# A change to a kernel

A Trainium2 kernel in raw Bass. Each change is traced through the code before it is run; then its result is given, and at the end why.

## The inputs

The reference program's inputs, by name, type and shape:

~~~text
x: float32 [16, 128, 512]
ctx_2048: float32 [16, 128, 512]
L0_xattn_w: float32 [512]
L0_xattn_u: float32 [512]
L0_ffn_gate_w: float32 [8, 512]
L0_ffn_expert_gate_w: float32 [8, 256, 512]
L0_ffn_expert_up_w: float32 [8, 256, 512]
L0_ffn_expert_down_w: float32 [8, 512, 256]
L0_ffn_shared_gate_w: float32 [1024, 512]
L0_ffn_shared_up_w: float32 [1024, 512]
L0_ffn_shared_down_w: float32 [512, 1024]
L0_ffn_shared_expert_gate_w: float32 [1, 512]
~~~

## The kernel

This version passes the check below. Parts that the changes do not touch are left out, as marked.

~~~python
from contextlib import ExitStack
import concourse.bass as bass
from concourse import mybir
F32, F16, I32, U32 = mybir.dt.float32, mybir.dt.float16, mybir.dt.int32, mybir.dt.uint32
ALU, ACT, AX = mybir.AluOpType, mybir.ActivationFunctionType, mybir.AxisListType
ds = bass.ds
P = 128
B, T, H = 16, 128, 512
E, IE, IS, TOPK = 8, 256, 1024, 2
HC = H // P
IC = IE // P
SU = IS // IE
# ... lines 13 to 19 stand in the diff
XS = 1024.0
EPS = 1e-5
# ... lines 22 to 25 left out
WKV0 = E * UW
SH0 = WKV0 + 4 * 2 * H
# ... lines 28 to 36 stand in the diff
def span(ap, start, n):
    return ap[:, start:start + n] if isinstance(start, int) else ap[:, ds(start, n)]
def rows(dram, t):
    return dram[t * P:(t + 1) * P, :] if isinstance(t, int) else dram[ds(t * P, P), :]
# ... lines 41 to 48 stand in the diff
        turn(i, j=i - LAG, se=i - LAG, he=i - (LAG + 1), le=i - (LAG + 2))
    turn(LAG + E - 1, j=E - 1, he=E - 2, le=E - 3)
    turn(LAG + E, j=E, le=E - 2)
    with eng.Fori(LAG + E + 1, B - 2) as i:
        turn(i, j=i - LAG)
# ... lines 54 to 62 left out
def build(nc, x, ctx_t, wu, wr, wgu, wd, out):
    ctx = ExitStack()
    with ctx:
        def sb(name, shape, dt=F32):
            return ctx.enter_context(nc.sbuf_tensor(name, shape, dt))
        def bank(name):
# ... lines 69 to 80 stand in the diff
        hb = [sb(f"hb{i}", [P, IE]) for i in range(2)]
        hx = [sb(f"hx{i}", [P, 2 * IE], F16) for i in range(2)]
        junk = sb("junk", [P, GUW // 2], mybir.dt.bfloat16)
        ident, ones, tri = sb("ident", [P, P]), sb("ones", [P, P]), sb("tri", [P, P])
# ... lines 85 to 88 left out
        ssq, ssqe = sb("ssq", [P, 2 * SU]), sb("ssqe", [P, 4])
        scw, scf, sci = sb("scw", [P, 2]), sb("scf", [P, 10]), sb("sci", [P, 9], I32)
# ... lines 91 to 117 stand in the diff
        HT, DN = bank("HT"), bank("DN")
        small_ld, x_ld, c_ld, e_ld = sems("small_ld x_ld c_ld e_ld")
        sh_ld, sh_lo = sems("sh_ld0 sh_ld1 sh_ld2 sh_ld3"), sems("sh_lo0 sh_lo1 sh_lo2 sh_lo3")
        xn_st, out_st, added = sems("xn_st out_st added")
        consts, tables, tables_act = sems("consts tables tables_act")
        stat1, agg1, norm1, k_rdy, k_t, kp1, exps, v1, v2 = sems(
            "stat1 agg1 norm1 k_rdy k_t kp1 exps v1 v2")
        scans, nd, rcp, ymul, y_rdy, y_t, x1_rdy, stat2, agg2, norm2 = sems(
            "scans nd rcp ymul y_rdy y_t x1_rdy stat2 agg2 norm2")
        xn_rdy, xn_t, x_hi, x_lo, logits, lg_rdy, gate_tanh, top, gated = sems(
            "xn_rdy xn_t x_hi x_lo logits lg_rdy gate_tanh top gated")
# ... lines 129 to 136 stand in the diff
        def wkv(t, r, n=1):
            if isinstance(t, int):
                return wall[:, WKV0 + ((t % 2) * 4 + r) * H:WKV0 + ((t % 2) * 4 + r + n) * H]
            return wall[:, ds((t % 2) * (4 * H) + (WKV0 + r * H), n * H)]
        def wkv_chunk(t, r, c):
            off = WKV0 + r * H + c * T
            if isinstance(t, int):
                return wall[:, (t % 2) * 4 * H + off:(t % 2) * 4 * H + off + T]
            return wall[:, ds((t % 2) * (4 * H) + off, T)]
# ... lines 146 to 152 stand in the diff
            return wall16[:, 2 * base + off:2 * base + off + n] if isinstance(base, int) \
                else wall16[:, ds(base * 2 + off, n)]
        def gate_up(base, lo, c, n=1):
            return split(base, lo * GUW + c * 2 * IE, n * 2 * IE)
        def down(base, lo, c, n=1):
# ... lines 158 to 162 left out
        def plain(eng):
            eng.sem_inc(waited, 1)
        block = ctx.enter_context(nc.Block())
        @block.sync
        def _(sp):
            def load_x(t):
                wait_from(sp, out_st, (t - (NB - 1)) * 16)
                plain(sp)
                wait_from(sp, x_ld, t * 16)
                plain(sp)
                sp.dma_start(xrow(t), rows(x, t)).then_inc(x_ld, 16)
            def load_ctx(t):
                wait_from(sp, y_rdy, t - 1)
                plain(sp)
                wait_from(sp, c_ld, t * 16)
                plain(sp)
                sp.dma_start(part(cb, t), rows(ctx_t, t)).then_inc(c_ld, 16)
# ... lines 180 to 186 stand in the diff
                wait_from(sp, out_st, j * 16)
                plain(sp)
                sp.dma_start(rows(out, j), xrow(j)).then_inc(out_st, 16)
            def load_expert(e):
                base = (e + 1) * UW
                wait_from(sp, e_ld, e * 32)
                plain(sp)
                if not (isinstance(e, int) and e < 2):
                    for s in range(SU):
                        sp.wait_ge(sh_lo[s], 1)
                src = (wgu[e], wd[e]) if isinstance(e, int) else tuple(
                    w[ds(e, 1), :, :].rearrange("a p n -> (a p) n") for w in (wgu, wd))
                sp.dma_start(span(wall, base, GUW), src[0]).then_inc(e_ld, 16)
                sp.dma_start(span(wall, base + GUW, DW), src[1]).then_inc(e_ld, 16)
            sp.dma_start(wu_sb[:], wu).then_inc(small_ld, 16)
# ... lines 202 to 211 stand in the diff
                sp.dma_start(span(wall, (4 + s) * UW + GUW, DW), wd[E + s]).then_inc(sh_ld[s], 16)
# ... lines 213 to 221 stand in the diff
                if se is not None and not (isinstance(se, int) and se < 2):
                    load_expert(se)
                if not is_first:
# ... lines 225 to 241 stand in the diff
        @block.gpsimd
# ... lines 243 to 251 stand in the diff
            link(pool.memset(ones[:], 1.0))
            link(pool.memset(ident[:], 0.0))
            link(pool.affine_select(out=ident[:], in_=ident[:], compare_op=ALU.not_equal, fill=1.0,
                                    base=0, pattern=[[-1, P]], channel_multiplier=1))
            link(pool.affine_select(out=tri[:], in_=ones[:], compare_op=ALU.is_gt, fill=0.0,
# ... lines 257 to 268 stand in the diff
                pool.wait_ge(stats_rdy, t + 1)
                wait_from(pool, used, t)
                plain(pool)
                nc.gpsimd.tensor_scalar(nrm[:, k, 0:1], mv[:, k, 1:2], EPS, None, ALU.add).then_inc(steps, 1)
                nc.gpsimd.tensor_scalar(nrm[:, k, 1:2], mv[:, k, 0:1], -1.0, None, ALU.mult).then_inc(steps, 1)
# ... lines 274 to 276 left out
                nc.gpsimd.tensor_tensor(nrm[:, k, 3:4], nrm[:, k, 1:2], nrm[:, k, 2:3], ALU.mult).then_inc(steps, 1)
            def second_product(t):
                pool.wait_ge(c_ld, t * 16 + 16)
                pool.wait_ge(exps, t + 1)
                nc.gpsimd.tensor_tensor(wkv(t, 3), wkv(t, 2), part(cb, t), ALU.mult).then_inc(v2, 1)
            def expert_lo(e, k):
# ... lines 283 to 289 left out
                ins = nc.gpsimd.tensor_tensor(lo, span(wall, raw, GUW // 2), hi, ALU.subtract)
                if k == 2:
                    ins.then_inc(w_lo, 1)
            def scales(k, row):
                base = 0 if isinstance(k, int) and k == 0 else k * SCALE_STEPS + 1
                TS, n = nc.gpsimd.tensor_scalar, 0
                def step(ins, wait=True):
                    nonlocal n
                    n += 1
                    ins.then_inc(scale_step, 1)
                    if wait:
                        pool.wait_ge(scale_step, base + n)
                        plain(pool)
# ... lines 303 to 314 left out
                step(TS(sci[:, 4:9], scf[:, 4:9], float(1 << 23), None, ALU.mult))
# ... lines 316 to 325 stand in the diff
                    norm(i + 1, 0, agg1, norm1, k_rdy)
                second_product(i)
                if le is not None:
                    for k in range(3):
# ... lines 330 to 348 stand in the diff
                    pool.wait_ge(gather[r], (j - r) // GATHERS * 16)
# ... lines 350 to 356 stand in the diff
                pool.indirect_dma_start(xg[r], None, xn_dram, bass.IndirectOffsetOnAxis(ap=idx[r][:, 0:1], axis=0)
                                        ).then_inc(gather[r], 16)
            def add_rows(j, r):
                wait_from(pool, added, j * 16)
                plain(pool)
                pool.tensor_copy(adx[r][:], span(idsi, j, 1)).then_inc(adx_rdy, 1)
# ... lines 363 to 366 left out
                pool.indirect_dma_start(out, bass.IndirectOffsetOnAxis(ap=adx[r][:, 0:1], axis=0), ye[r], None,
                                        compute_op=ALU.add).then_inc(added, 16)
# ... lines 369 to 384 left out
        def _(act):
# ... lines 386 to 390 left out
            nc.scalar.activation(wkvc[:, 6, :], wkvc[:, 5, :], ACT.Exp).then_inc(tables_act, 1)
# ... lines 392 to 399 left out
            def second_norm(t):
                act.wait_ge(norm2, (t + 1) * NORM_STEPS)
# ... lines 402 to 408 stand in the diff
            def both_exps(t):
# ... lines 410 to 414 left out
                nc.scalar.activation(wkv(t, 0), wkv(t, 1), ACT.Exp).then_inc(exps, 1)
            def act_hi(t):
                act.wait_ge(xn_t, t + 1)
                if not isinstance(t, int) or t >= NX:
                    act.wait_ge(gu, (t - NX + 1) * SU)
# ... lines 420 to 459 left out
            def expert_piece(e, k):
# ... lines 461 to 470 left out
                else:
                    act.wait_ge(w_hi, e * 3 + (2 * SU + 2 + k - 3))
                    plain(act)
                    nc.scalar.activation(raw, raw, ACT.Copy, scale=scale(e, S_GU if k < 5 else S_D)).then_inc(w_ws, 1)
            first_norm(0)
# ... lines 476 to 482 stand in the diff
                    if se is not None:
# ... lines 484 to 520 left out
                piece(4)
# ... lines 522 to 529 stand in the diff
                n = SU * j
                unit_hi(n - 1, 1)
                for u in range(SU):
                    unit_tanh(n + u, u % 2, SHARED)
                    beside(u)
                    if u < SU - 1:
                        unit_hi(n + u, u % 2)
            def last_of_mix(u):
# ... lines 538 to 545 left out
                        expert_square(E - 1, k)
# ... lines 547 to 555 stand in the diff
            def gathered_hi(j, r):
                act.wait_ge(g_t, j + 1)
                wait_from(act, gu, N_EXP + j - 1)
                nc.scalar.activation(xe[r][:, 0:H], XT[:], ACT.Copy, scale=XS).then_inc(g_hi, 1)
            def expert_unit(j, r, ahead=True):
                e = act.value_load(span(eidi[0:1, :], j, 1), min_val=0, max_val=E - 1)
                if ahead:
                    gathered_hi(j + 1, 1 - r)
                unit_hi(N_EXP + j - 1, (N_EXP + 1 + r) % 2)
                unit_tanh(N_EXP + j, (N_EXP + r) % 2, e)
            act.wait_ge(rt_pos, 2)
# ... lines 567 to 575 left out
        def _(pe):
# ... lines 577 to 592 left out
            def router(t, sums_before=None):
                pe.wait_ge(x_lo, t + 1)
                if isinstance(t, int) and t == 0:
                    pe.wait_ge(wr_lo, 1)
                wait_from(pe, lg_rdy, t)
                if sums_before is not None:
                    pe.wait_ge(sq_red, sums_before)
                for m in range(3 * HC):
                    c, (xp, wp) = m // 3, HI_LO[m % 3]
                    ins = nc.tensor.matmul(LG[:, 0:RN], span(xt, (t % NX) * (2 * H) + (xp * H + c * P), P),
                                           wr_hl[:, wp, c * RN:(c + 1) * RN], start=m == 0, stop=m == 3 * HC - 1)
                ins.then_inc(logits, 1)
            def sum_squares(k, squares, routed):
                pe.wait_ge(sq, squares)
                wait_from(pe, lg_rdy, routed)
                wait_from(pe, sq_red, k)
                if isinstance(k, int) and k == 1:
                    nc.tensor.matmul(LG[:, 0:2 * SU], ones[:], ssq[:], start=True, stop=True).then_inc(sq_sum, 1)
# ... lines 611 to 616 stand in the diff
                    ins = nc.tensor.matmul(GU[par][:], lhs(xp, c), gate_up(base, wp, c), start=m == 0,
# ... lines 618 to 632 left out
            def unit(n, par, lhs, base, before, between=None):
# ... lines 634 to 642 left out
                products(par, lhs, base, 6, 3 * HC).then_inc(gu, 1)
            def shared_down(j, u):
                return sh_base(u), u == 0, u == SU - 1, j
            def shared_units(j, beside=lambda u: None):
                lhs = lambda xp, c: span(xt, (j % NX) * (2 * H) + (xp * H + c * P), P)
                for u in range(SU):
                    if isinstance(j, int) and j == 0:
                        pe.wait_ge(sh_lo[u], 1)
                    if u >= 2:
                        before = shared_down(j, u - 2)
                    else:
                        before = None if isinstance(j, int) and j == 0 else shared_down(j - 1, SU - 2 + u)
                    unit(SU * j + u, u % 2, lhs, sh_base(u), before)
                    beside(u)
# ... lines 657 to 669 stand in the diff
                        sum_squares(1, 2 * SU + 1, 0)
# ... lines 671 to 679 stand in the diff
                    if not is_last:
                        keys_t(i + 1)
                    y_back(i)
# ... lines 683 to 708 stand in the diff
                wait_from(pe, g_lo, j)
# ... lines 710 to 712 left out
            def expert_unit(j, r, ahead=True):
                base = expert_of(j)
                if isinstance(j, int) and j < 2:
                    before = shared_down(B - 1, SU - 2 + j)
                else:
                    before = (expert_of(j - 2), True, True, j + (B - 2))
                pe.wait_ge(g_lo, j + 1)
                unit(N_EXP + j, r % 2, lambda xp, c: xe[r % 2][:, xp * H + c * P:xp * H + (c + 1) * P], base, before,
                     (lambda: gathered_t(j + 1, (r + 1) % GATHERS)) if ahead else None)
# ... lines 722 to 736 left out
        def _(dve):
            TT, STT = nc.vector.tensor_tensor, nc.vector.scalar_tensor_tensor
# ... lines 739 to 752 left out
            def add_now(t):
# ... lines 754 to 756 left out
                TT(now, now, before, ALU.add).then_inc(nd, 1)
# ... lines 758 to 763 left out
            def quotient(t):
# ... lines 765 to 771 stand in the diff
                                        ALU.mult).then_inc(y_rdy, 1)
# ... lines 773 to 787 left out
            def act_lo(t):
                dve.wait_ge(x_hi, t + 1)
                STT(xt_row(t, 1), XT[:], XS, xt_row(t, 0), ALU.mult, ALU.subtract).then_inc(x_lo, 1)
            def top2_gate(t):
                dve.wait_ge(lg_rdy, t + 1)
                plain(dve)
                nc.vector.max(mx8[:], lgt[:, 0:E]).then_inc(top, 1)
                dve.wait_ge(top, t * TOP_STEPS + 1)
                plain(dve)
                nc.vector.max_index(ix8[:], mx8[:], lgt[:, 0:E]).then_inc(top, 1)
# ... lines 798 to 808 stand in the diff
                    plain(dve)
# ... lines 810 to 816 left out
                ins.then_inc(sq_red, 1)
                dve.wait_ge(sq_red, k + 1)
                TS = nc.vector.tensor_scalar
                TS(sci[:, 0:2], scw[:].bitcast(I32), 23, None, ALU.logical_shift_right).then_inc(exponents, 1)
# ... lines 821 to 824 left out
            def shared_lo(s):
                raw, base = (4 + s) * UW, sh_base(s)
                dve.wait_ge(w_hi, 2 * s + 3)
                STT(gate_up(base, 1, 0, HC), span(wall, raw, GUW), scale(SHARED, S_GU), gate_up(base, 0, 0, HC),
                    ALU.mult, ALU.subtract)
                STT(down(base, 1, 0, IC), span(wall, raw + GUW, DW), scale(SHARED, S_D), down(base, 0, 0, IC),
                    ALU.mult, ALU.subtract).then_inc(sh_lo[s], 1)
            def last_expert_lo():
                e = E - 1
                dve.wait_ge(w_hi, 2 * SU + 1 + 3 * E)
                STT(gate_up(e * UW, 1, 0, HC), span(wall, (e + 1) * UW, GUW), scale(e, S_GU),
                    gate_up(e * UW, 0, 0, HC), ALU.mult, ALU.subtract)
                STT(down(e * UW, 1, 0, IC), span(wall, (e + 1) * UW + GUW, DW), scale(e, S_D),
                    down(e * UW, 0, 0, IC), ALU.mult, ALU.subtract).then_inc(w_lo, 1)
# ... lines 839 to 858 left out
            link = Link(dve, tables)
# ... lines 860 to 875 left out
            read_sums(0)
# ... lines 877 to 883 stand in the diff
                keys(i)
                if not is_first:
# ... lines 886 to 892 stand in the diff
                scan_e(i)
# ... lines 894 to 917 left out
                if not (isinstance(i, int) and i < 2):
# ... lines 919 to 927 stand in the diff
                hidden_lo(n - 1, 1)
                for u in range(SU):
                    hidden(n + u, u % 2, SHARED)
                    if u == 1:
                        accumulate(j - 1)
                    beside(u)
                    if u < SU - 1:
                        hidden_lo(n + u, u % 2)
# ... lines 936 to 1003 stand in the diff
                STT(xe[r][:, H:2 * H], XT[:], XS, xe[r][:, 0:H], ALU.mult, ALU.subtract).then_inc(g_lo, 1)
            def expert_rows(j, r):
                e = dve.value_load(span(eidi[0:1, :], j, 1), min_val=0, max_val=E - 1)
                if isinstance(j, int) and j < 2:
# ... lines 1008 to 1021 stand in the diff
                    expert_rows(j - 2, r)
# ... lines 1023 to 1034 stand in the diff
def kernel(**inputs):
    import numpy as np
# ... lines 1037 to 1063 left out
~~~

## The check

Each version is built for the chip and then run in the instruction-level simulator with its race detector on. The run must end, and the outputs must be finite and agree with the reference within bounds. A version can fail by a data race, a semaphore race, a deadlock, NaN or inf, wrong values, a read of memory that it has not written, or a refusal by the build. The simulator fills memory that was never written with NaN and refuses most reads of bytes that still belong to an earlier tile. The race detector takes semaphore waits and drains, with what follows from them, as order. Queue order serves between TensorE's matmuls and transposes, except in the row-tile case below; on another engine it does not order a compute instruction's write after an earlier compute instruction's read, whatever the distance. It also counts as data races, when nothing orders them, two engines on one PSUM bank and 32-partition quadrant, reads included; two matmuls from different row tiles of one tiling mode into one bank and quadrant; and two Pool instructions in which different Q7 cores both read or both write the same 16 partitions, the cores being counted from each operand's start partition. A wait on an engine's compute instruction covers its earlier compute instructions. Most reads of SBUF or PSUM bytes last written under another tensor's name are refused, padding included.

## Change 1, to the kernel above

~~~diff
--- before.py
+++ after.py
@@ -13,7 +13,7 @@
 NSLOT = (TOPK * B * T + E * (P - 1)) // P
 GUW, DW = HC * 2 * IE, IC * H
 UW = GUW + DW
-LAG = 3
+LAG = 2
 NX = LAG + 1
 NB = 6
 SPLIT0 = 1
@@ -28,9 +28,11 @@
 N_EXP = SU * B
 GATHERS = 4
 PADS = B * T
+LISTS = E * B
+XW = H + E
 TOP_STEPS, GATE_STEPS, NORM_STEPS, SCALE_STEPS = 5, 1, 4, 10
 CONSTS, WKVC = 17, 6
-RT_EXP, RT_MASK = 2, 5
+LIST_STEPS, ZEROS, PROBS = 4, 5, 4
 def wait_from(eng, sem, value):
     if not (isinstance(value, int) and value <= 0):
         eng.wait_ge(sem, value)
@@ -41,8 +43,7 @@
 def turns(eng, turn):
     for i in range(SPLIT0):
         turn(i)
-    turn(SPLIT0, shared_split=0)
-    turn(SPLIT0 + 1, shared_split=2)
+    turn(SPLIT0, shared_split=True)
     turn(LAG, j=0, se=0)
     turn(LAG + 1, j=1, se=1, he=0)
     with eng.Fori(LAG + 2, LAG + E - 1) as i:
@@ -69,12 +70,13 @@
             return ctx.enter_context(nc.psum_tensor(name, [P, 512], F32))
         def sems(names):
             return [ctx.enter_context(nc.semaphore(n)) for n in names.split()]
-        xn_dram = nc.dram_tensor("xn_rows", (B * T + P, H), F32).ap()
-        ids_dram = nc.dram_tensor("slots", (NSLOT * P, 2), I32).ap()
+        xn_dram = nc.dram_tensor("xn_rows", (B * T + P, XW), F32).ap()
+        ids_dram = nc.dram_tensor("lists", ((LISTS + 1) * P, 1), I32).ap()
+        ids_tiles = ids_dram.rearrange("(r p) a -> r (p a)", p=P)
         wall = sb("wall", [P, SH0 + SU * UW])
         wall16 = wall[:, :].bitcast(F16)
         xt = sb("xt", [P, NX * 2 * H], F16)
-        xb, cb = sb("xb", [P, NB * H]), sb("cb", [P, 2 * H])
+        xb, cb = sb("xb", [P, NB * XW]), sb("cb", [P, 2 * H])
         kb, yb, xnb = sb("kb", [P, H]), sb("yb", [P, H]), sb("xnb", [P, H])
         growth, decay = sb("growth", [P, HC * T]), sb("decay", [P, HC * T])
         th = [sb(f"th{i}", [P, IE]) for i in range(2)]
@@ -91,27 +93,26 @@
         scl = sb("scl", [P, (E + 2) * 5])
         lgt, mx8, ix8 = sb("lgt", [P, RN]), sb("mx8", [P, 8]), sb("ix8", [P, 8], U32)
         sg = sb("sg", [P, 1])
-        lga, mxa, ixa = sb("lga", [P, B * E]), sb("mxa", [P, B * TOPK]), sb("ixa", [P, B * TOPK])
+        lga, mxa, chosen = sb("lga", [P, B * E]), sb("mxa", [P, B]), sb("chosen", [P, TOPK])
         gate = sb("gate", [P, B])
-        posi, pairs = sb("posi", [P, TOPK, B], I32), sb("pairs", [P, TOPK, B, 2], I32)
+        ones2, mask, pos2 = sb("ones2", [P, TOPK, E]), sb("mask", [P, E]), sb("pos2", [P, TOPK, E])
+        starts, counts, pos = sb("starts", [P, E]), sb("counts", [P, E]), sb("pos", [P, E])
+        posi, toki, listi = sb("posi", [P, TOPK], I32), sb("toki", [P, 1], I32), sb("listi", [P, 1], I32)
         eidi, idsi, wsl = sb("eidi", [P, NSLOT], I32), sb("idsi", [P, NSLOT], I32), sb("wsl", [P, NSLOT])
         idx = [sb(f"idx{i}", [P, 1], I32) for i in range(GATHERS)]
         adx = [sb(f"adx{i}", [P, 1], I32) for i in range(2)]
-        iota8, iotaj, restart = sb("iota8", [P, E]), sb("iotaj", [P, NSLOT]), sb("restart", [P, E * B])
+        iota8, iotaj, iotap = sb("iota8", [P, E]), sb("iotaj", [P, NSLOT]), sb("iotap", [P, 1])
         gy = sb("gy", [P, 2])
         def taken(n, at=[0]):
             at[0] += n
             return cb[:, at[0] - n:at[0]]
-        r_d, r_m, r_one0, r_one1, r_mask = taken(B * E), taken(B * TOPK), taken(B * E), taken(B * E), taken(B * E)
-        r_tot, r_incl, r_pos, r_prod = growth[:, 0:128], growth[:, 128:256], growth[:, 256:384], growth[:, 384:512]
-        r_sum, r_inv, r_posf = taken(B), taken(B), taken(TOPK * B)
+        r_d, r_sum, r_inv = taken(B * E), taken(B), taken(B)
         r_cnt, r_tiles, r_end, r_off = taken(E).bitcast(I32), taken(E), taken(E), taken(E)
-        r_cmp, r_eid = taken(NSLOT * E), taken(NSLOT)
-        ids_back = yb[0:NSLOT, 0:2 * P].bitcast(I32).rearrange("j (p a) -> j p a", a=2)
-        ids_float, ids_weight = yb[0:NSLOT, 2 * P:3 * P], yb[0:NSLOT, 3 * P:4 * P]
+        r_cmp, r_eid, r_row, r_one, r_of = taken(NSLOT * E), taken(NSLOT), taken(E), taken(E), taken(2)
+        ids_back, ids_float = yb[0:NSLOT, 0:P].bitcast(I32), yb[0:NSLOT, P:2 * P]
         late = [(B - NB + k) % NB for k in range(NB)]
-        xg = [xb[:, k * H:(k + 1) * H] for k in late[0:GATHERS]]
-        ye = [xb[:, k * H:(k + 1) * H] for k in late[GATHERS:]]
+        xg = [xb[:, k * XW:(k + 1) * XW] for k in late[0:GATHERS]]
+        ye = [xb[:, k * XW:k * XW + H] for k in late[GATHERS:]]
         xe = [kb[:, :].bitcast(F16), xnb[:, :].bitcast(F16)]
         KT, YT, XT, LG = bank("KT"), bank("YT"), bank("XT"), bank("LG")
         GU = [bank("GU0"), bank("GU1")]
@@ -129,8 +130,8 @@
         gu, tanh, a1, h_rdy, h_t, h_hi, h_lo, dn, dn_free = sems("gu tanh a1 h_rdy h_t h_hi h_lo dn dn_free")
         sq, sq_sum, sq_red, exponents, scale_step, w_hi, w_ws, w_lo = sems(
             "sq sq_sum sq_red exponents scale_step w_hi w_ws w_lo")
-        rt, rt_exp, rt_sums, rt_pos, ids_zero, ids_zst, scattered, ids_ld, ids_f, ids_t, ids_rdy = sems(
-            "rt rt_exp rt_sums rt_pos ids_zero ids_zst scattered ids_ld ids_f ids_t ids_rdy")
+        token, masked, ranked, listed, probs_st, weighed, rt, rt_exp, rt_pos, ids_zero, ids_zst, scattered, ids_ld, ids_f, ids_t, ids_rdy = sems(
+            "token masked ranked listed probs_st weighed rt rt_exp rt_pos ids_zero ids_zst scattered ids_ld ids_f ids_t ids_rdy")
         gather = sems("gather0 gather1 gather2 gather3")
         idx_rdy, adx_rdy, g_t, g_hi, g_lo, wr_lo, gyr, waited = sems(
             "idx_rdy adx_rdy g_t g_hi g_lo wr_lo gyr waited")
@@ -146,7 +147,7 @@
         def part(buf, t):
             return buf[:, (t % 2) * H:(t % 2 + 1) * H] if isinstance(t, int) else buf[:, ds((t % 2) * H, H)]
         def xrow(t):
-            return span(xb, (t % NB) * H, H)
+            return span(xb, (t % NB) * XW, H)
         def xt_row(t, lo):
             return span(xt, (t % NX) * (2 * H) + lo * H, H)
         def split(base, off, n):
@@ -180,7 +181,7 @@
             def store_xn(t):
                 sp.wait_ge(xn_rdy, t + 1)
                 plain(sp)
-                sp.dma_start(rows(xn_dram, t), xnb[:]).then_inc(xn_st, 16)
+                sp.dma_start(rows(xn_dram, t)[:, 0:H], xnb[:]).then_inc(xn_st, 16)
             def store_sum(j):
                 sp.wait_ge(dn_free, j + 1)
                 plain(sp)
@@ -202,10 +203,11 @@
             sp.dma_start(wr_raw[:], wr).then_inc(small_ld, 16)
             load_x(0)
             load_ctx(0)
-            sp.wait_ge(ids_zero, 3)
-            sp.dma_start(ids_dram.rearrange("(j p) a -> j (p a)", p=P),
-                         xnb[0:NSLOT, 0:2 * P].bitcast(I32)).then_inc(ids_zst, 16)
-            sp.dma_start(xn_dram[PADS:PADS + P, :], yb[:]).then_inc(ids_zst, 16)
+            sp.wait_ge(ids_zero, 2)
+            sp.dma_start(ids_tiles[0:LISTS, :], xnb[:, 0:P].bitcast(I32)).then_inc(ids_zst, 16)
+            sp.dma_start(ids_tiles[LISTS:LISTS + 1, :], xnb[0:1, 0:P].bitcast(I32)).then_inc(ids_zst, 16)
+            sp.dma_start(xn_dram[PADS:PADS + P, 0:H], yb[:]).then_inc(ids_zst, 16)
+            sp.dma_start(xn_dram[PADS:PADS + P, H:XW], yb[:, 0:E]).then_inc(ids_zst, 16)
             sp.dma_start(out[PADS:PADS + P, :], yb[:]).then_inc(ids_zst, 16)
             for s in range(SU):
                 sp.dma_start(span(wall, (4 + s) * UW, GUW), wgu[E + s]).then_inc(sh_ld[s], 16)
@@ -213,9 +215,10 @@
                 if s == 0:
                     load_x(1)
                     load_ctx(1)
+                    load_x(2)
             load_expert(0)
             load_expert(1)
-            def turn(i, j=None, se=None, he=None, le=None, shared_split=None):
+            def turn(i, j=None, se=None, he=None, le=None, shared_split=False):
                 is_first, is_last = isinstance(i, int) and i == 0, isinstance(i, int) and i == B - 1
                 if not is_first and not is_last:
                     load_ctx(i + 1)
@@ -225,17 +228,18 @@
                     store_xn(i - 1)
                 if j is not None and not (isinstance(j, int) and j == 0):
                     store_sum(j - 1)
-                if not (isinstance(i, int) and i >= B - 2):
+                if not (isinstance(i, int) and (i == 0 or i >= B - 2)):
                     load_x(i + 2)
             turns(sp, turn)
             store_xn(B - 1)
             sp.wait_ge(y_rdy, B)
             load_expert(E - 1)
-            for j in range(B - LAG - 1, B - 1):
+            store_sum(B - LAG - 1)
+            sp.wait_ge(rt, PROBS)
+            sp.dma_start(xn_dram[0:PADS, H:XW].rearrange("(t p) e -> p t e", p=P),
+                         r_d.rearrange("p (t e) -> p t e", e=E)).then_inc(probs_st, 16)
+            for j in range(B - LAG, B - 1):
                 store_sum(j)
-            sp.wait_ge(scattered, TOPK * B * 16)
-            sp.dma_start(ids_back.rearrange("j p a -> j (p a)"),
-                         ids_dram.rearrange("(j p) a -> j (p a)", p=P)).then_inc(ids_ld, 16)
             store_sum(B - 1)
             sp.wait_ge(out_st, 16 * B)
             sp.wait_ge(added, 16 * NSLOT)
@@ -243,9 +247,7 @@
         def _(pool):
             link = Link(pool, consts)
             pool.memset(yb[:], 0.0).then_inc(ids_zero, 1)
-            slots = xnb[0:NSLOT, 0:2 * P].bitcast(I32).rearrange("j (p a) -> j p a", a=2)
-            pool.memset(slots[:, :, 1:2], 0).then_inc(ids_zero, 1)
-            pool.iota(slots[:, :, 0:1], [[1, P]], base=PADS, channel_multiplier=0).then_inc(ids_zero, 1)
+            pool.iota(xnb[:, 0:P].bitcast(I32), [[1, P]], base=PADS, channel_multiplier=0).then_inc(ids_zero, 1)
             for buf in (ssq, ssqe, scf, sci):
                 link(pool.memset(buf[:], 0))
             link(pool.memset(mhalf[:], -0.5))
@@ -257,12 +259,11 @@
                                     base=0, pattern=[[1, P]], channel_multiplier=-1))
             link(pool.iota(decay[:], [[0, HC], [1, T]], base=0, channel_multiplier=0,
                            allow_small_or_imprecise_dtypes=True))
-            for k in range(TOPK):
-                link(pool.iota(pairs[:, k, :, 0:1], [[P, B]], base=0, channel_multiplier=1))
-            for buf, pattern in (iota8, [[1, E]]), (iotaj, [[1, NSLOT]]), (restart, [[0, E], [1, B]]):
-                link(pool.iota(buf[:], pattern, base=0, channel_multiplier=0,
+            link(pool.iota(toki[:], [[0, 1]], base=0, channel_multiplier=1))
+            for buf, pattern, channel in ((iota8, [[1, E]], 0), (iotaj, [[1, NSLOT]], 0), (iotap, [[0, 1]], 1),
+                                          (starts, [[B * T, E]], 0), (counts, [[B * T, E]], 0)):
+                link(pool.iota(buf[:], pattern, base=0, channel_multiplier=channel,
                                allow_small_or_imprecise_dtypes=True))
-            link(pool.tensor_scalar(restart[:], restart[:], 1.0, None, ALU.min))
             link(pool.memset(warm[:], 0.0))
             assert link.n == CONSTS
             def norm(t, k, stats_rdy, steps, used):
@@ -316,10 +317,24 @@
                 step(pool.tensor_copy(span(scl, row * 5, 5).bitcast(I32), sci[:, 4:9]))
                 assert n == SCALE_STEPS
             norm(0, 0, agg1, norm1, k_rdy)
+            def scatter(t):
+                if isinstance(t, int) and t == 0:
+                    pool.wait_ge(ids_zst, ZEROS * 16)
+                else:
+                    pool.wait_ge(scattered, t * (TOPK * 16))
+                    plain(pool)
+                    pool.tensor_scalar(toki[:], toki[:], P, None, ALU.add).then_inc(token, 1)
+                    pool.wait_ge(token, t)
+                    plain(pool)
+                pool.wait_ge(listed, t * LIST_STEPS + LIST_STEPS)
+                plain(pool)
+                for k in range(TOPK):
+                    pool.indirect_dma_start(ids_dram, bass.IndirectOffsetOnAxis(ap=posi[:, k:k + 1], axis=0),
+                                            toki[:], None).then_inc(scattered, 16)
             scales(0, ROUTER)
             nc.gpsimd.tensor_scalar(scale(ROUTER, YINV), scale(ROUTER, TANH), 2.0, None,
                                     ALU.mult).then_inc(scale_step, 1)
-            def turn(i, j=None, se=None, he=None, le=None, shared_split=None):
+            def turn(i, j=None, se=None, he=None, le=None, shared_split=False):
                 if not (isinstance(i, int) and i == 0):
                     norm(i - 1, 1, agg2, norm2, xn_rdy)
                 if not (isinstance(i, int) and i == B - 1):
@@ -330,19 +345,22 @@
                         expert_lo(le, k)
                 if se is not None:
                     scales(se + 2, se)
-                if shared_split == 0:
+                if not (isinstance(i, int) and i < 3):
+                    scatter(i - 3)
+                if shared_split:
                     scales(1, SHARED)
             turns(pool, turn)
             norm(B - 1, 1, agg2, norm2, xn_rdy)
             scales(E + 1, E - 1)
-            pool.wait_ge(ids_zst, 48)
-            pool.wait_ge(rt_pos, 1)
-            for t in range(B):
-                for k in range(TOPK):
-                    pool.indirect_dma_start(ids_dram, bass.IndirectOffsetOnAxis(ap=posi[:, k, t:t + 1], axis=0),
-                                            pairs[:, k, t, :], None).then_inc(scattered, 16)
-            pool.wait_ge(ids_rdy, 2)
+            for t in range(B - 3, B):
+                scatter(t)
+            pool.wait_ge(scattered, TOPK * B * 16)
+            pool.wait_ge(rt_pos, 2)
+            pool.indirect_dma_start(ids_back, None, ids_tiles,
+                                    bass.IndirectOffsetOnAxis(ap=listi[0:NSLOT, 0:1], axis=0)).then_inc(ids_ld, 16)
+            pool.wait_ge(ids_rdy, 1)
             pool.wait_ge(xn_st, 16 * B)
+            pool.wait_ge(probs_st, 16)
             pool.wait_ge(out_st, 16 * (B - 2))
             def gather_tile(j, r):
                 if not isinstance(j, int):
@@ -350,7 +368,7 @@
                 elif j >= GATHERS:
                     pool.wait_ge(gather[r], j // GATHERS * 16)
                 pool.tensor_copy(idx[r][:], span(idsi, j, 1)).then_inc(idx_rdy, 1)
-                wait_from(pool, g_t, j - GATHERS + 1)
+                wait_from(pool, weighed, j - GATHERS + 1)
                 plain(pool)
                 pool.wait_ge(idx_rdy, j + 1)
                 plain(pool)
@@ -402,7 +420,7 @@
                 wait_from(act, xn_t, t)
                 wait_from(act, xn_st, 16 * t)
                 if isinstance(t, int) and t == 0:
-                    act.wait_ge(ids_zst, 48)
+                    act.wait_ge(ids_zst, ZEROS * 16)
                 plain(act)
                 nc.scalar.activation(xnb[:], xrow(t), ACT.Identity, bias=nrm[:, 1, 3:4],
                                      scale=nrm[:, 1, 2:3]).then_inc(xn_rdy, 1)
@@ -476,7 +494,7 @@
             act.wait_ge(scale_step, SCALE_STEPS + 1)
             nc.scalar.activation(wr_hl[:, 0, :], wr_raw[:], ACT.Copy, scale=scale(ROUTER, S_GU)).then_inc(w_hi, 1)
             shared_square(0)
-            def turn(i, j=None, se=None, he=None, le=None, shared_split=None):
+            def turn(i, j=None, se=None, he=None, le=None, shared_split=False):
                 is_first, is_last = isinstance(i, int) and i == 0, isinstance(i, int) and i == B - 1
                 n = None if j is None else j * SU
                 def square_(k):
@@ -522,8 +540,8 @@
                 piece(5)
                 if is_first:
                     shared_square(3)
-                if shared_split is not None:
-                    for s in (shared_split, shared_split + 1):
+                if shared_split:
+                    for s in range(SU):
                         shared_hi(s)
             turns(act, turn)
             def shared_tile(j, beside=lambda u: None):
@@ -547,9 +565,8 @@
                 if u == 3:
                     expert_piece(E - 1, 0)
             shared_tile(B - LAG, last_of_mix)
-            act.wait_ge(rt, RT_EXP)
+            act.wait_ge(rt, 1)
             nc.scalar.activation(r_d, r_d, ACT.Exp).then_inc(rt_exp, 1)
-            nc.scalar.activation(r_m, r_m, ACT.Exp).then_inc(rt_exp, 1)
             shared_tile(B - LAG + 1, lambda u: expert_piece(E - 1, 1 + u) if u < 2 else None)
             for j in range(B - LAG + 2, B):
                 shared_tile(j)
@@ -611,6 +628,13 @@
                     return
                 nc.tensor.matmul(LG[:, 0:2], ones[:], ssqe[:, 0:2], start=True, stop=False)
                 nc.tensor.matmul(LG[:, 0:2], ones[:], ssqe[:, 2:4], start=False, stop=True).then_inc(sq_sum, 1)
+            def ranks(t):
+                pe.wait_ge(masked, t * 2 + 2)
+                pe.wait_ge(lg_rdy, t + 2 if not isinstance(t, int) else min(t + 2, B))
+                if isinstance(t, int) and t == B - 1:
+                    pe.wait_ge(sq_red, E + 2)
+                nc.tensor.matmul(LG[:, 16:16 + E], tri[:], mask[:], start=True, stop=True)
+                nc.tensor.matmul(LG[:, 16 + E:16 + 2 * E], ones[:], mask[:], start=True, stop=True).then_inc(ranked, 1)
             def products(par, lhs, base, first, last):
                 for m in range(first, last):
                     c, (xp, wp) = m // 3, HI_LO[m % 3]
@@ -657,13 +681,11 @@
             pe.wait_ge(consts, CONSTS)
             sum_squares(0, 1, 0)
             keys_t(0)
-            def turn(i, j=None, se=None, he=None, le=None, shared_split=None):
+            def turn(i, j=None, se=None, he=None, le=None, shared_split=False):
                 is_first, is_last = isinstance(i, int) and i == 0, isinstance(i, int) and i == B - 1
                 if j is None:
                     if not is_first:
                         xn_t_(i - 1)
-                    if i >= 2:
-                        router(i - 2, 2)
                     keys_t(i + 1)
                     y_back(i)
                     if is_first:
@@ -671,9 +693,13 @@
                 else:
                     def beside(u):
                         if u == 0:
-                            router(i - 2, E + 1 if se is None else i - 1)
+                            if not (isinstance(i, int) and i < 4):
+                                pe.wait_ge(listed, (i - 4) * LIST_STEPS + 2)
+                            router(i - 2, E + 1 if se is None else i + (2 - LAG))
                         if u == 1:
                             xn_t_(i - 1)
+                        if u == 2 and not (isinstance(i, int) and i < 3):
+                            ranks(i - 3)
                         if u == 2 and se is not None:
                             sum_squares(se + 2, se * 3 + (2 * SU + 4), i - 1)
                     shared_units(j, beside)
@@ -683,26 +709,20 @@
             turns(pe, turn)
             def last_of_mix(u):
                 if u == 0:
+                    pe.wait_ge(listed, (B - 4) * LIST_STEPS + 2)
                     router(B - 2, E + 1)
                 if u == 1:
                     xn_t_(B - 1)
+                    ranks(B - 3)
                 if u == 2:
+                    pe.wait_ge(listed, (B - 3) * LIST_STEPS + 2)
                     router(B - 1)
+                    ranks(B - 2)
                     sum_squares(1 + E, 2 * SU + 1 + 3 * E, B)
             shared_units(B - LAG, last_of_mix)
-            def route_sums(u):
-                if u > 0:
-                    return
-                pe.wait_ge(rt, RT_MASK)
-                pe.wait_ge(sq_red, E + 2)
-                nc.tensor.matmul(KT[:, 0:B * E], tri[:], r_mask, start=True, stop=True)
-                nc.tensor.matmul(LG[:, 0:B * E], ones[:], r_mask, start=True, stop=True).then_inc(rt_sums, 1)
-            shared_units(B - LAG + 1, route_sums)
-            for j in range(B - LAG + 2, B):
-                shared_units(j)
-            pe.wait_ge(ids_f, 2)
-            nc.tensor.transpose(KT[:, 0:NSLOT], ids_float, ident[0:NSLOT, 0:NSLOT])
-            nc.tensor.transpose(KT[:, NSLOT:2 * NSLOT], ids_weight, ident[0:NSLOT, 0:NSLOT]).then_inc(ids_t, 1)
+            shared_units(B - LAG + 1, lambda u: ranks(B - 1) if u == 0 else None)
+            pe.wait_ge(ids_f, 1)
+            nc.tensor.transpose(KT[:, 0:NSLOT], ids_float, ident[0:NSLOT, 0:NSLOT]).then_inc(ids_t, 1)
             def gathered_t(j, r):
                 pe.wait_ge(gather[r], 16 * (j // GATHERS + 1) if isinstance(j, int)
                            else ((j - r) // GATHERS) * 16 + 16)
@@ -765,7 +785,7 @@
                 dve.wait_ge(rcp, t * HC + HC)
                 wait_from(dve, y_t, t)
                 if isinstance(t, int) and t == 0:
-                    dve.wait_ge(ids_zst, 48)
+                    dve.wait_ge(ids_zst, ZEROS * 16)
                 TT(yb[:], wkv(t, 3), wkv(t, 2), ALU.mult).then_inc(ymul, 1)
                 dve.wait_ge(ymul, t + 1)
                 nc.vector.tensor_scalar(grid(yb[:])[:, :, 0:1], grid(part(cb, t))[:, :, 0:1], 1.0, None,
@@ -798,11 +818,26 @@
                 dve.wait_ge(gate_tanh, t + 1)
                 nc.vector.tensor_scalar(span(gate, t, 1), sg[:], 0.5, 0.5, ALU.mult, ALU.add).then_inc(gated, 1)
                 nc.vector.tensor_scalar(span(lga, t * E, E), lgt[:, 0:E], 1.0, None, ALU.mult).then_inc(top, 1)
-                nc.vector.tensor_scalar(span(mxa, t * TOPK, TOPK), mx8[:, 0:TOPK], 1.0, None,
-                                        ALU.mult).then_inc(top, 1)
+                nc.vector.tensor_scalar(span(mxa, t, 1), mx8[:, 0:1], 1.0, None, ALU.mult).then_inc(top, 1)
                 dve.wait_ge(top, t * TOP_STEPS + 2)
-                nc.vector.tensor_scalar(span(ixa, t * TOPK, TOPK), ix8[:, 0:TOPK], 1.0, None,
-                                        ALU.mult).then_inc(top, 1)
+                wait_from(dve, masked, t * 2)
+                nc.vector.tensor_scalar(chosen[:], ix8[:, 0:TOPK], 1.0, None, ALU.mult).then_inc(top, 1)
+            def choices(t):
+                dve.wait_ge(top, t * TOP_STEPS + TOP_STEPS)
+                wait_from(dve, listed, t * LIST_STEPS)
+                TT(ones2[:], iota8[:].unsqueeze(1).to_broadcast([P, TOPK, E]),
+                   chosen[:].unsqueeze(2).to_broadcast([P, TOPK, E]), ALU.is_equal).then_inc(masked, 1)
+                dve.wait_ge(masked, t * 2 + 1)
+                TT(mask[:], ones2[:, 0, :], ones2[:, 1, :], ALU.add).then_inc(masked, 1)
+            def places(t):
+                dve.wait_ge(ranked, t + 1)
+                TT(pos[:], counts[:], LG[:, 16:16 + E], ALU.add).then_inc(listed, 1)
+                dve.wait_ge(listed, t * LIST_STEPS + 1)
+                TT(counts[:], counts[:], LG[:, 16 + E:16 + 2 * E], ALU.add).then_inc(listed, 1)
+                TT(pos2[:], ones2[:], pos[:].unsqueeze(1).to_broadcast([P, TOPK, E]), ALU.mult).then_inc(listed, 1)
+                dve.wait_ge(listed, t * LIST_STEPS + 3)
+                wait_from(dve, scattered, t * (TOPK * 16))
+                nc.vector.tensor_reduce(posi[:], pos2[:], AX.X, ALU.add).then_inc(listed, 1)
             def read_sums(k):
                 if not isinstance(k, int) or k > 0:
                     dve.wait_ge(scale_step, k * SCALE_STEPS + 1)
@@ -877,7 +912,7 @@
             dve.wait_ge(w_hi, 1)
             STT(wr_hl[:, 1, :], wr_raw[:], scale(ROUTER, S_GU), wr_hl[:, 0, :], ALU.mult,
                 ALU.subtract).then_inc(wr_lo, 1)
-            def turn(i, j=None, se=None, he=None, le=None, shared_split=None):
+            def turn(i, j=None, se=None, he=None, le=None, shared_split=False):
                 is_first, is_last = isinstance(i, int) and i == 0, isinstance(i, int) and i == B - 1
                 n = None if j is None else j * SU
                 later = n is not None and not (isinstance(j, int) and j == 0)
@@ -886,7 +921,9 @@
                     residual(i - 1)
                 if not is_last:
                     stats1(i + 1)
-                if shared_split == 0:
+                if not (isinstance(i, int) and i < 3):
+                    choices(i - 3)
+                if shared_split:
                     read_sums(1)
                 if later:
                     hidden_lo(n - 1, 1)
@@ -919,9 +956,11 @@
                     top2_gate(i - 2)
                 if se is not None:
                     read_sums(se + 2)
-                if shared_split is not None:
-                    shared_lo(shared_split)
-                    shared_lo(shared_split + 1)
+                if not (isinstance(i, int) and i < 3):
+                    places(i - 3)
+                if shared_split:
+                    for s in range(SU):
+                        shared_lo(s)
             turns(dve, turn)
             def shared_tile(j, beside=lambda u: None):
                 n = SU * j
@@ -936,68 +975,63 @@
             def last_of_mix(u):
                 if u == 0:
                     residual(B - 1)
+                    choices(B - 3)
                 if u == 1:
                     top2_gate(B - 2)
                     act_lo(B - 1)
                 if u == 2:
+                    places(B - 3)
+                    choices(B - 2)
+                if u == 3:
+                    read_sums(E + 1)
                     top2_gate(B - 1)
-                    read_sums(E + 1)
-            shared_tile(B - LAG, last_of_mix)
+                    places(B - 2)
+                    choices(B - 1)
+                    probabilities()
             step = Link(dve, rt)
-            def te(ap):
-                return ap.rearrange("p (t e) -> p t e", t=B)
-            def et(ap):
-                return ap.rearrange("p (e t) -> p e t", e=E)
-            def choice(k, buf):
-                return buf[:, :].rearrange("p (t k) -> p t k", k=TOPK)[:, :, k:k + 1]
-            def route_choices():
+            def probabilities():
+                r3 = r_d.rearrange("p (t e) -> p t e", e=E)
                 dve.wait_ge(top, TOP_STEPS * B)
-                step(TT(te(r_d), te(lga[:]), choice(0, mxa).to_broadcast([P, B, E]), ALU.subtract))
-                step(TT(r_m.rearrange("p (t k) -> p t k", k=TOPK), mxa[:, :].rearrange("p (t k) -> p t k", k=TOPK),
-                        choice(0, mxa).to_broadcast([P, B, TOPK]), ALU.subtract))
-                assert step.n == RT_EXP
-                for k, one in enumerate((r_one0, r_one1)):
-                    step(TT(te(one), iota8[:].unsqueeze(1).to_broadcast([P, B, E]),
-                            choice(k, ixa).to_broadcast([P, B, E]), ALU.is_equal))
-                step(TT(r_mask, r_one0, r_one1, ALU.add))
-                assert step.n == RT_MASK
-                dve.wait_ge(rt_exp, 2)
-                step(nc.vector.tensor_reduce(r_sum, te(r_d), AX.X, ALU.add))
+                step(TT(r3, lga[:, :].rearrange("p (t e) -> p t e", e=E),
+                        mxa[:].unsqueeze(2).to_broadcast([P, B, E]), ALU.subtract))
+                dve.wait_ge(rt_exp, 1)
+                step(nc.vector.tensor_reduce(r_sum, r3, AX.X, ALU.add))
                 step(nc.vector.reciprocal(r_inv, r_sum))
-                for k in range(TOPK):
-                    step(TT(pairs[:, k, :, 1:2].bitcast(F32), choice(k, r_m), r_inv.unsqueeze(2), ALU.mult))
-            def route_slots():
-                dve.wait_ge(rt_sums, 1)
-                step(nc.vector.tensor_copy(et(r_tot), LG[:, 0:B * E].rearrange("p (t e) -> p e t", t=B)))
-                step(nc.vector.tensor_tensor_scan(r_incl, restart[:], r_tot, 0.0, ALU.mult, ALU.add))
-                step(TT(r_tot, r_incl, r_tot, ALU.subtract))
-                count = et(r_incl)[:, :, B - 1:B]
-                step(nc.vector.tensor_scalar(r_cnt.unsqueeze(2), count, float(P - 1), None, ALU.add))
-                step(nc.vector.tensor_scalar(r_cnt, r_cnt, P.bit_length() - 1, None, ALU.logical_shift_right))
+                step(TT(r3, r3, r_inv.unsqueeze(2).to_broadcast([P, B, E]), ALU.mult))
+                assert step.n == PROBS
+            def tiles_of_lists():
+                TS = nc.vector.tensor_scalar
+                dve.wait_ge(listed, LIST_STEPS * B)
+                step(TT(r_one, counts[:], starts[:], ALU.subtract))
+                step(TS(r_cnt, r_one, float(P - 1), None, ALU.add))
+                step(TS(r_cnt, r_cnt, P.bit_length() - 1, None, ALU.logical_shift_right))
                 step(nc.vector.tensor_copy(r_tiles, r_cnt))
                 step(nc.vector.tensor_tensor_scan(r_end, ones[:, 0:E], r_tiles, 0.0, ALU.mult, ALU.add))
                 step(TT(r_off, r_end, r_tiles, ALU.subtract))
-                step(STT(et(r_tot), r_off.unsqueeze(2).to_broadcast([P, E, B]), float(P), et(r_tot),
-                         ALU.mult, ALU.add))
-                step(TT(te(r_pos), KT[:, 0:B * E].rearrange("p (t e) -> p t e", t=B),
-                        r_tot.rearrange("p (e t) -> p t e", e=E), ALU.add))
-                for k, one in enumerate((r_one0, r_one1)):
-                    step(TT(r_prod, r_pos, one, ALU.mult))
-                    step(nc.vector.tensor_reduce(r_posf[:, k * B:(k + 1) * B], te(r_prod), AX.X, ALU.add))
-                nc.vector.tensor_copy(posi[:, :, :].rearrange("p k t -> p (k t)"), r_posf).then_inc(rt_pos, 1)
+                step(TS(r_one, r_end, iotap[:], None, ALU.is_le))
+                step(nc.vector.tensor_reduce(r_of[:, 0:1], r_one, AX.X, ALU.add))
+                step(TS(r_of[:, 0:1], r_of[:, 0:1], float(E - 1), None, ALU.min))
+                step(TS(r_one, iota8[:], r_of[:, 0:1], None, ALU.is_equal))
+                step(STT(r_row, iota8[:], float(B), r_off, ALU.mult, ALU.subtract))
+                step(TT(r_row, r_row, r_one, ALU.mult))
+                step(nc.vector.tensor_reduce(r_of[:, 1:2], r_row, AX.X, ALU.add))
+                step(TS(listi[:], r_of[:, 1:2], iotap[:], float(LISTS), ALU.add, ALU.min))
                 step(TT(r_cmp.rearrange("p (j e) -> p j e", e=E), iotaj[:].unsqueeze(2).to_broadcast([P, NSLOT, E]),
                         r_end.unsqueeze(1).to_broadcast([P, NSLOT, E]), ALU.is_ge))
                 step(nc.vector.tensor_reduce(r_eid, r_cmp.rearrange("p (j e) -> p j e", e=E), AX.X, ALU.add))
-                nc.vector.tensor_scalar(eidi[:], r_eid, float(E - 1), None, ALU.min).then_inc(rt_pos, 1)
-            route_choices()
-            shared_tile(B - LAG + 1, lambda u: route_slots() if u == 0 else None)
-            for j in range(B - LAG + 2, B):
-                shared_tile(j, lambda u: last_expert_lo() if (j, u) == (B - 1, 0) else None)
+                TS(eidi[:], r_eid, float(E - 1), None, ALU.min).then_inc(rt_pos, 2)
+            shared_tile(B - LAG, last_of_mix)
+            def route_ends(u):
+                if u == 0:
+                    places(B - 1)
+                if u == 1:
+                    tiles_of_lists()
+                if u == 2:
+                    last_expert_lo()
+            shared_tile(B - LAG + 1, route_ends)
             dve.wait_ge(ids_ld, 16)
-            nc.vector.tensor_copy(ids_float.unsqueeze(2), ids_back[:, :, 0:1]).then_inc(ids_f, 1)
-            nc.vector.tensor_copy(ids_weight.unsqueeze(2), ids_back[:, :, 1:2].bitcast(F32)).then_inc(ids_f, 1)
+            nc.vector.tensor_copy(ids_float, ids_back).then_inc(ids_f, 1)
             dve.wait_ge(ids_t, 1)
-            nc.vector.tensor_copy(wsl[:], KT[:, NSLOT:2 * NSLOT]).then_inc(ids_rdy, 1)
             nc.vector.tensor_copy(idsi[:], KT[:, 0:NSLOT]).then_inc(ids_rdy, 1)
             def gathered_lo(j, r):
                 dve.wait_ge(g_hi, j + 1)
@@ -1008,14 +1042,17 @@
                     dve.wait_ge(out_st, 16 * B)
                 else:
                     dve.wait_ge(added, j * 16 - 16)
+                dve.wait_ge(weighed, j + 1)
                 dve.wait_ge(dn, j + (N_EXP + 1))
                 nc.vector.tensor_scalar(ye[r], DN[:], scale(e, YINV), span(wsl, j, 1), ALU.mult,
                                         ALU.mult).then_inc(dn_free, 1)
-            def expert_unit(j, r, ahead=True):
+            def expert_unit(j, q, ahead=True):
+                r = q % 2
                 e = dve.value_load(span(eidi[0:1, :], j, 1), min_val=0, max_val=E - 1)
                 if ahead:
                     gathered_lo(j + 1, 1 - r)
                 hidden_lo(N_EXP + j - 1, 1 - r)
+                nc.vector.tensor_scalar(span(wsl, j, 1), span(xg[q], e + H, 1), 1.0, None, ALU.mult).then_inc(weighed, 1)
                 if isinstance(j, int) and j == 1:
                     accumulate(B - 1)
                 if not (isinstance(j, int) and j < 2):
@@ -1023,12 +1060,13 @@
                 hidden(N_EXP + j, r, e)
             dve.wait_ge(rt_pos, 2)
             gathered_lo(0, 0)
-            for j in range(4):
-                expert_unit(j, j % 2)
-            with dve.Fori(2, NSLOT // 2) as m:
-                expert_unit(m * 2, 0)
-                expert_unit(m * 2 + 1, 1)
-            expert_unit(NSLOT - 1, 0, ahead=False)
+            for j in range(GATHERS):
+                expert_unit(j, j)
+            with dve.Fori(1, (NSLOT - GATHERS) // GATHERS + 1) as m:
+                for q in range(GATHERS):
+                    expert_unit(m * GATHERS + q, q)
+            for j in range(NSLOT // GATHERS * GATHERS, NSLOT):
+                expert_unit(j, j % GATHERS, ahead=j < NSLOT - 1)
             expert_rows(NSLOT - 2, NSLOT % 2)
             hidden_lo(N_EXP + NSLOT - 1, 0)
             expert_rows(NSLOT - 1, (NSLOT - 1) % 2)
~~~

### Trace

1. Hunks in order.
- LAG 3→2, NX 4→3; new LISTS=128, XW=520, LIST_STEPS=4, ZEROS=5, PROBS=4.
- `turns`: one shared split turn instead of two.
- DRAM: `xn_rows` gets 8 extra columns; `lists` is 129*128 rows of one int32. `xb` rows are 520 wide.
- SBUF: new mask, counts, pos and list buffers; `posi` is reshaped; `restart` and `pairs` go; `cb` scratch is recut.
- Semaphores: token, masked, ranked, listed, probs_st and weighed come; rt_sums goes.
- SP: five initial stores, early `load_x(2)`, probabilities store, no ids load.
- Pool: constants recut, `scatter(t)` per tile, ids gather by `listi`, gathers wait on `weighed`.
- ACT: waits, one Exp, four shared_hi in one turn.
- PE: `ranks` into LG[:, 16:32], new `listed` waits, one ids transpose.
- DVE: `choices`, `places`, `probabilities`, `tiles_of_lists`, weight read from `xg`.

2. Turns. turn(0), turn(1, split), turn(2, j=0, se=0), turn(3, j=1, se=1, he=0), Fori 4..8 with j=2..6, se=2..6, he=1..5, le=0..4, then 9 (j=7, he=6, le=5) and 10 (j=8, le=6). The offsets between se, he and le are as before. Growth in SBUF is 192 B for `xb`, while `xt` gives back 2 KiB.

3. Constants. Six links go (two pairs, three iotas, one min) and six come (toki and five iotas), so CONSTS=17 holds. `ids_zero` reaches 2. `ids_zst` gets 5 DMAs, 80, and its printed waits use ZEROS*16. `cb` scratch: 128+16+16+32+312+39+8+8+2=561 of 1024 columns, with NSLOT=39.

4. Can unit 0 of tile j=i-2 read `xt` too early, since `router(i-2)` with its x_lo wait now comes after unit 0? For j=0, `pe.wait_ge(sh_lo[u], 1)` comes first, and shared_lo ends DVE turn 1. The end position, `act_lo(B-1)` at u==1, suggests act_lo(i-1) in turn i, so act_lo(0) precedes shared_lo. For later j, unit n reuses the GU bank that hidden(n-2) read, which is u==2 of the previous tile and after act_lo at u==1. The bank-free wait itself is in omitted lines. A reuse of GU requires it, and a wait on DVE covers its earlier work.

5. Does NX=3 overwrite a live slot? act_hi(t) waits gu (t-2)*4, which is all units of tile t-3. router(t-3) is at u==0 of that same PE turn, before those later units. That closes the slot reuse.

6. LG bank, middle turn i=6. PE: router(4) waits listed 2*4+2=10, both LG reads of places(2), and sq_red 6. ranks(3) waits masked 8 and lg_rdy 5, so the logits are out. Then sum_squares(6) writes LG[:, 0:2] with no wait on `listed`. Does it collide with places(3) reading LG? On DVE, read_sums(6) stands before places(3) and waits for that sum, so the read starts after the matmuls complete. The Trainium skill's PSUM page says start clears bits and not data, so columns 16:32 survive. `pos` and `counts` are the only LG reads of places, covered by listed +2.

7. LG at the end. ranks(13) waits masked 28, lg_rdy 15. router(15) waits listed 54. ranks(14) waits masked 30, lg_rdy 16; sum_squares(9) follows. DVE u==3 runs read_sums(9), then top2_gate(15), places(14), choices(15). ranks(15) waits masked 32, which follows places(14), and sq_red 10. Ordered throughout.

8. mask, ones2, chosen. choices(t) waits top 5t+5 and listed 4t; top2_gate has five increments. chosen's rewrite waits masked 2t. choices(i-3) precedes top2_gate(i-2) in a turn, and the tail keeps that order. mask is rewritten after places(t-1), which waited `ranked`. These close.

9. Deadlock at the tail? places(13) needs scattered 416, so scatters 0..12, and Pool's turn 15 issues scatter(12). places(14) needs scatter(13), behind scales(9), which needs read_sums(9), placed before places(14) on DVE. probabilities() waits rt_exp; ACT reaches it after shared_tile(14), whose expert_piece(7,0) needs scales(9), already served. PE does not need DVE past hidden there. SP: store_sum(13) needs dn_free 14 from accumulate(13) at u==1, then rt 4. last_expert_lo at u==2 needs pieces 0..2, and piece 2 is at ACT u==1. No cycle.

10. scatter(t). toki starts as p; for t≥1 it waits scattered 32t, adds 128, waits token t. Token value p+128t is right. DVE rewrites posi after scattered 32t. The initial fill is ordered by ids_zst 80. The two DMAs of a tile write different list rows.

11. Values. tri is 1 for j>p, giving exclusive ranks; list e starts at 2048e. Slot p belongs to the number of ends ≤ p, capped at 7, and listi = p+16e-off, capped at 128. An unused slot points past list 7's used tiles or at tile 128, both filled with PADS+i, distinct within a tile. Pad rows have zero weights. Weight is exp(l-max)/sum, stored per row in columns 512..519 for 128-row tiles by "(t p) e -> p t e".

12. Gather buffers. gather_tile(j) waits weighed j-3 in place of g_t. Is the transpose of tile j-4 covered? weighed(j-4) follows gathered_lo(j-3) on DVE, which waits g_hi, which waits g_t j-2. Covered. DVE's read of xg[q] at e+512 ≤ 519 follows gathered_lo(j), behind gather via PE and ACT. Slots 4,5,0,1 held tiles 10..13, stored by out_st 14*16. Pool also waits xn_st 256 and probs_st 16. Pool's loop order is left out; with four buffers, gather(j+4) needs weighed(j), which depends only on gather j+1 and adds well behind.

13. DVE unit loop: j 0..3, m 1..8 gives 4..35, then 36..38 with ahead false at 38. Parity q%2 matches. wsl(j) is waited by weighed j+1 before expert_rows(j).

14. ids. ids_back is gathered into yb after scattered 512 and rt_pos 2; the last use of yb by PE precedes residual(15) on DVE. One transpose [39,128] → KT[:, 0:39], then idsi and ids_rdy 1. These counts agree.

15. Legality. `tensor_reduce(posi[:], ...)` adds straight into int32, where the old code reduced to fp32 and then copied. Whether the builder's accumulation check objects to an int32 output is not shown. `then_inc(rt_pos, 2)` on a compute instruction is new too: the Trainium skill's overview says compute semaphores increment by 1, and whether 2 is refused is not shown. DVE operands have at most one PSUM input (LG with counts). Pointer scalars iotap and r_of are fp32 [P,1].

16. Weighing. The riskiest new access is places(t) reading LG beside sum_squares, closed by `read_sums(se + 2)` standing before `places(i - 3)`. Every traced order and value closes. What remains is a possible build refusal over the int32 reduce or the increment of 2, neither established. The forecast is a pass.

Verdict before the run: it passes the check (chance of passing: 73 in 100).

### Result

The version was refused by the build.

~~~text
ValueError: Not accumulating in float32! This might be a precision bug. Fix or silence `with nc.allow_low_precision(reason=...):`
  line 964, in _: turns(dve, turn)
  line 48, in turns: turn(LAG + 1, j=1, se=1, he=0)
  line 960, in turn: places(i - 3)
  line 840, in places: nc.vector.tensor_reduce(posi[:], pos2[:], AX.X, ALU.add).then_inc(listed, 1)
~~~

## Trying a fix

Step 15 of the trace already found this fault: at line 840, reached through `places(i - 3)` at line 960, `tensor_reduce(posi[:], pos2[:], AX.X, ALU.add)` accumulates into the I32 tile `posi`. The sum needs an F32 destination, then a separate conversion; the other printed reduces write F32.

~~~diff
--- before.py
+++ after.py
@@ -33,5 +33,5 @@
 TOP_STEPS, GATE_STEPS, NORM_STEPS, SCALE_STEPS = 5, 1, 4, 10
 CONSTS, WKVC = 17, 6
-LIST_STEPS, ZEROS, PROBS = 4, 5, 4
+LIST_STEPS, ZEROS, PROBS = 5, 5, 4
 def wait_from(eng, sem, value):
     if not (isinstance(value, int) and value <= 0):
@@ -99,4 +99,5 @@
         starts, counts, pos = sb("starts", [P, E]), sb("counts", [P, E]), sb("pos", [P, E])
         posi, toki, listi = sb("posi", [P, TOPK], I32), sb("toki", [P, 1], I32), sb("listi", [P, 1], I32)
+        posf = sb("posf", [P, TOPK])
         eidi, idsi, wsl = sb("eidi", [P, NSLOT], I32), sb("idsi", [P, NSLOT], I32), sb("wsl", [P, NSLOT])
         idx = [sb(f"idx{i}", [P, 1], I32) for i in range(GATHERS)]
@@ -837,6 +838,8 @@
                 TT(pos2[:], ones2[:], pos[:].unsqueeze(1).to_broadcast([P, TOPK, E]), ALU.mult).then_inc(listed, 1)
                 dve.wait_ge(listed, t * LIST_STEPS + 3)
+                nc.vector.tensor_reduce(posf[:], pos2[:], AX.X, ALU.add).then_inc(listed, 1)
+                dve.wait_ge(listed, t * LIST_STEPS + 4)
                 wait_from(dve, scattered, t * (TOPK * 16))
-                nc.vector.tensor_reduce(posi[:], pos2[:], AX.X, ALU.add).then_inc(listed, 1)
+                nc.vector.tensor_copy(posi[:], posf[:]).then_inc(listed, 1)
             def read_sums(k):
                 if not isinstance(k, int) or k > 0:
~~~

The reduce now ends in F32, and the copy waits for it at count 4 and for the old scatters. `LIST_STEPS` = 5 moves every tile's waits together; the `+ 2` waits still name the two LG reads. `choices` waits for the whole previous tile, so `posf` is free again. The tile adds 8 bytes per partition of data. The refused build may hide another fault, such as `then_inc(rt_pos, 2)` or a race over `cb` scratch. Chance of passing: 68 in 100.

The patched version read memory that it had not written, or went out of bounds.

~~~text
RuntimeError: Attempt to read data for sbuf tensor xt (id: 7) accessed memory that's uninitialized
~~~

### A second try, on top of the first

The run shows that the first fault is gone: the build passes. Another one, which it hid, now shows. The message names `xt` but no line. In a mixed turn PE runs `shared_units(i - LAG, beside)`, whose unit 0 reads tile j of `xt` before `beside(0)` issues `router(i - 2)` with its `pe.wait_ge(x_lo, t + 1)`. With `LAG` = 3 that router had waited for tile j a turn earlier. The change to `LAG` = 2 makes it router(j), after the read. Step 4 of the trace replaced that wait by an inferred place of `act_lo` and a bank wait in left-out lines; likely `act_lo` stands later in the DVE turn. The repair must put tile j's `x_lo` count ahead of unit 0. `shared_units` is the one place that serves prologue, loops and tail.

~~~diff
--- before.py
+++ after.py
@@ -670,4 +670,5 @@
                 return sh_base(u), u == 0, u == SU - 1, j
             def shared_units(j, beside=lambda u: None):
+                pe.wait_ge(x_lo, j + 1)
                 lhs = lambda xp, c: span(xt, (j % NX) * (2 * H) + (xp * H + c * P), P)
                 for u in range(SU):
~~~

Count j+1 comes from `act_lo(j)`, which follows the `x_hi` wait, so both halves of the tile are written before unit 0. It needs only `xn_t_(j)`, which PE issued one turn earlier, so no cycle should arise; in the tail `act_lo(B - 1)` stands at u == 1 of tile 14. Remaining risks are a different early reader in left-out lines, and a later race or count fault that this early stop hid. Chance of passing: 66 in 100.

The patched version passed the check.

The pass confirms both repairs together: they cure the faults for the check; the patched version was not run on a chip. Where `act_lo` stands was a guess at left-out lines. The first try's "already found this fault" says too much: step 15 named the risk and left it as "not shown". The second forecast's "needs only `xn_t_(j)`" is false: `act_hi` also holds `act.wait_ge(gu, (t - NX + 1) * SU)`. In mixed turns the wait in `router(i - 2)` is now redundant. Unit 0 gives up any start before `act_lo(j)`; the change otherwise stays.

## Why change 1 failed

The builder wants a float32 output for an add reduction. That rule comes from the message; no loop value or semaphore count matters to it. Before the change the sum went to `r_posf`, an fp32 slice of `cb`, and a `tensor_copy` made the integers.

The sums were never large: at most 7 * 2048 + 2047 = 16383, far below 2^24, under which the Trainium skill calls VectorE's fp32 arithmetic exact for integers.

The second fault falls under the check's rule against reading memory that the run has not written. A wait protects only what follows it on PE, so the one inside `router` cannot cover a unit issued before it. What protected unit 0 was the `x_lo` wait of `router(j)`, which the longer lag had put one turn ahead of it.

On a chip. The build refuses this version, so no program exists and nothing reaches a chip.

The trace in hindsight. Step 15 went wrong. It saw the integer output and the old fp32 reduction, then left the matter as "not shown", and step 16 forecast a pass. The removed lines and the other add reductions, into `r_sum`, `r_eid` and `r_of`, all use fp32 outputs; the exception deserved more weight.

The same step's other doubt, `then_inc(rt_pos, 2)`, was no fault for this check: the patched version keeps it and passes. The Trainium skill's overview does say compute semaphores increment by 1, so the two disagree, and the pass settles nothing about the chip.

Step 4 closed the `xt` read order on what the end position "suggests" about `act_lo` and on a bank-free wait in omitted lines. The runs refute that closure: with the reduction alone mended, the run stopped on `xt`, and the added `pe.wait_ge(x_lo, j + 1)` let it pass. Which tile was read too early is not shown. The sentence "Every traced order and value closes" in step 16 is false with it.

To carry over. When a `tensor_reduce` with add gets an output that is not float32, such as int32, check it against the builder's float32 accumulation rule, however small the sums are; the message names `nc.allow_low_precision` as the way to silence it. When it shortens a lag, find for each early reader a wait that stands ahead of it in printed code.
